# A change to a kernel

A Trainium2 kernel in Tile. Each change is traced through the code before it is run; then its result is given, and at the end why.

## The inputs

From the reference program:

~~~python
kernel_name = 'mk_adj_preln_d4_adj_256_d86bb6'
~~~

The reference program's inputs, by name, type and shape:

~~~text
x: float32 [128, 64, 256]
adj: float32 [64, 64]
L0_gnn_W1: float32 [512, 256]
L0_gnn_b1: float32 [512]
L0_gnn_g1: float32 [512]
L0_gnn_be1: float32 [512]
L0_gnn_W2: float32 [256, 512]
L0_gnn_b2: float32 [256]
L0_gnn_g2: float32 [256]
L0_gnn_be2: float32 [256]
L1_gnn_Wg0: float32 [256, 256]
L1_gnn_bg0: float32 [256]
L1_gnn_Wg1: float32 [256, 256]
L1_gnn_bg1: float32 [256]
L1_gnn_Wih: float32 [4, 1024, 256]
L1_gnn_Whh: float32 [4, 1024, 256]
L1_gnn_bih: float32 [4, 1024]
L1_gnn_bhh: float32 [4, 1024]
L2_gnn_Wqkv: float32 [256, 768]
L2_gnn_Wo: float32 [256, 256]
L3_gnn_W: float32 [256, 768]
~~~

## The kernel

This version passes the check below. Parts that the changes do not touch are left out, as marked.

~~~python
from contextlib import ExitStack
import concourse.bass as bass
import concourse.tile as tile
from concourse import mybir
from concourse.masks import make_identity
from concourse._compat import with_exitstack
F32 = mybir.dt.float32
AF = mybir.ActivationFunctionType
OP = mybir.AluOpType
AX = mybir.AxisListType
P = 128
EPS = 1e-5
# ... lines 13 to 36 left out
):
    nc = tc.nc
    B, T, D = x.shape
    H0 = w1t.shape[1]
    KD = D // P
    KH = H0 // P
    G = 4 * D
    KG = G // P
    SKIP = wih_t.shape[0]
    HEADS = 4
    HD = D // HEADS
    CH = 512
    NJ = CH // P
    NB = CH // T
    NCH = B * T // CH
    SUP = 2
    Q = P // 32
# ... lines 54 to 56 left out
    const = ctx.enter_context(tc.tile_pool(name="const", bufs=1))
    res = ctx.enter_context(tc.tile_pool(name="res", bufs=1))
    small = ctx.enter_context(tc.tile_pool(name="small", bufs=4))
    def pool(name, bufs, side="left"):
        stack = ExitStack()
        return stack.enter_context(tc.tile_pool(name=name, bufs=bufs, side=side,
# ... lines 63 to 70 left out
    def bank(name, tag="ps"):
        return psum[0][0].tile([P, CH], F32, tag=tag, name=name, bufs=psum[0][1][tag])
# ... lines 73 to 78 left out
        nc.gpsimd.tensor_scalar(dst, src, eps, None, op0=OP.add)
# ... lines 80 to 100 left out
        nc.vector.tensor_scalar(rows, an, dinv, None, op0=OP.mult)
# ... lines 102 to 117 left out
        ps = bank(f"idle_{name}")
        for i in range(n):
            nc.tensor.transpose(ps[:, :P], ident, ident)
    def ln_stats(src, name, tiles=range(NJ)):
# ... lines 122 to 141 left out
    def ln_apply(dst, src, mv, rstd, name, tiles=range(NJ), by_pool=False):
# ... lines 143 to 164 left out
        banks = [bank(f"agg{e}_{name}").rearrange("p (k j t) -> p k j t", j=NJ, t=T) for e in range(2)]
# ... lines 166 to 183 left out
    def to_tokens(src, name):
        banks = [bank(f"at{h}_{name}") for h in range(NJ // 2)]
        for j in range(NJ):
            for k in range(KD):
                f = j % 2 * D + k * P
                nc.tensor.transpose(banks[j // 2][:, f : f + P], src(k, j), ident)
        return banks
    dram = ctx.enter_context(tc.tile_pool(name="dram", bufs=4, space=bass.MemoryType.DRAM))
    def put(mid, name, tag="far", bufs=12):
        far = dram.tile([P, Q, CH * KD // Q], F32, tag=tag, name=f"far_{name}", bufs=bufs)
        nc.sync.dma_start(far, mid)
        return far
    def get(dst, far):
        src = far.rearrange("(a t) b n -> b t a n", a=Q)
        for b in range(Q):
            nc.sync.dma_start(dst[b * 32 : (b + 1) * 32], src[b])
    def reorder(dst, far, pairs):
        for i in range(2):
            for e in range(2):
                q = 2 * i + e if pairs else 2 * e + i
                v = far.rearrange("(x y n) (z r) d -> x y n z (r d)", x=2, y=2, r=2)
# ... lines 205 to 214 left out
    def add_squares(dst, base, src):
        for h in range(2):
            q = slice(h * Q // 2, (h + 1) * Q // 2)
            def part(a):
                return a.rearrange("p j (k q c) -> p q (j k) c", k=KD, q=Q)[:, q]
            nc.vector.tensor_add(part(dst), part(base), src[:, q].rearrange("p q (n c) -> p q n c", c=32))
    def bn_steps(stats, bn, pool, name, biased):
        n = stats.shape[1]
        mv = pool.tile([P, n, 2], F32, name=f"mv_{name}")
        sc = pool.tile([P, n], F32, name=f"sc_{name}")
        sh = pool.tile([P, n], F32, name=f"sh_{name}")
        for m in range(n):
            one = slice(m, m + 1)
            nc.vector.bn_aggr(mv[:, m, :], stats[:, m, :, :].rearrange("p c s -> p (c s)"))
            rsqrt(sc[:, one], mv[:, m, 1:2], EPS)
            yield
            if not biased:
                nc.vector.tensor_add(mv[:, m, 0:1], mv[:, m, 0:1], bn[:, 0, one])
            nc.vector.tensor_mul(sc[:, one], sc[:, one], bn[:, 1, one])
            nc.vector.tensor_mul(sh[:, one], mv[:, m, 0:1], sc[:, one])
            nc.vector.tensor_sub(sh[:, one], bn[:, 2, one], sh[:, one])
            if not biased:
                nc.vector.scalar_tensor_tensor(sh[:, one], bn[:, 0, one], sc[:, one], sh[:, one],
                                               op0=OP.mult, op1=OP.add)
            yield sc, sh
    def differences(engine, dst, b11, b12, b21, b22, third=None):
        t1, t2, t3, t4 = dst
        return [lambda: engine.tensor_tensor(t1, b12, b11, OP.subtract),
                lambda: ((third or engine).tensor_tensor(t3, b22, b12, OP.subtract),
                         engine.tensor_tensor(t2, b22, t1, OP.subtract)),
                lambda: engine.tensor_tensor(t4, b21, t2, OP.subtract)]
    GATES = (0, 2, 3, 1)
# ... lines 247 to 254 stand in the diff
    w0, close_w0 = pool("w0", 1)
    l0, close_l0 = pool("l0", 2)
    setup, close_setup = pool("setup", 1, "right")
    w1_sb = w0.tile([P, KD, H0], F32, name="w1_sb")
    st1 = w0.tile([P, KH, NCH, 6], F32, name="st1")
    z1, z1whole, h1, hs, aggs = {}, {}, {}, {}, {}
    xts, shifts = {}, {}
    halves2 = [slice(0, CH // 2), slice(CH // 2, CH)]
    def load0(c):
        if c < NCH:
            xts[c] = l0.tile([P, NJ, D], F32, tag="xt", name=f"xt_{c}", bufs=3)
# ... lines 266 to 268 left out
    def shift0(c, late):
        for mv, rstd in late:
            nmr = small.tile([P, NJ], F32, tag=f"ln_nmr{NJ}", name=f"nmr_a{c}")
            nc.gpsimd.tensor_tensor(nmr, mv[:, :, 0], rstd, OP.mult)
            nc.gpsimd.tensor_scalar(nmr, nmr, -1.0, None, op0=OP.mult)
            shifts[c] = rstd, nmr
    def apply0(c, *tiles):
        if c >= NCH:
            return
        if c not in hs:
            hs[c] = l0.tile([P, NJ, D], F32, tag="h", name=f"h_{c}")
        rstd, nmr = shifts[c]
        for j in tiles:
            nc.scalar.activation(hs[c][:, j, :], xts[c][:, j, :], AF.Relu, bias=nmr[:, j : j + 1],
                                 scale=rstd[:, j : j + 1])
    def aggregate0(c, by_both=True):
        aggs[c] = l0.tile([P, KD, CH], F32, tag="agg", name=f"agg_{c}")
        dst = aggs[c].rearrange("p k (j e t) -> p e (k j) t", e=2, t=T)
        for e, ps in enumerate(aggregate(hs.pop(c), ahat_t, f"a{c}")):
            if by_both and e == 0:
                nc.vector.tensor_copy(dst[:, e], ps)
            else:
                nc.scalar.copy(dst[:, e], ps)
    def new_z1(c):
        lo = res.tile([P, KD, CH], F32, tag=f"r{c}", name=f"z1a_{c}")
        hi = z1b.tile([P, KH - KD, CH], F32, tag=f"z{c}", name=f"z1b_{c}")
# ... lines 295 to 299 left out
    def block1(c, m, agg):
        ps = bank(f"z1_{c}_{m}")
# ... lines 302 to 304 left out
        nc.scalar.copy(z1[c][m], ps)
    class Seven1:
        def __init__(self, c):
            self.c, self.banks = c, {}
            agg = aggs.pop(c)
            b = {(k, j): agg[:, k, halves2[j]] for k in range(KD) for j in range(2)}
            t = l0b.tile([P, KH, CH], F32, tag="h1", name=f"t1_{c}").rearrange("p k n -> p (k n)")
# ... lines 312 to 316 left out
        def product(self, kind, tag):
            first = tag not in self.banks
            if first:
                self.banks[tag] = bank(f"{tag}1_{self.c}")
            for i in range(2):
                if kind in (1, 2, 4):
                    m, k = {1: (0, 0), 2: (0, 1), 4: (1, 1)}[kind]
                    w = w1_sb[:, k, (2 * m + i) * P : (2 * m + i + 1) * P]
                else:
                    w = w1_sums[:, {5: 0, 6: 1, 7: 2, 3: 3}[kind], i * P : (i + 1) * P]
                nc.tensor.matmul(self.banks[tag][:, i * CH // 2 : (i + 1) * CH // 2], w, self.at[kind],
                                 start=first and not i, stop=True, skip_group_check=True)
        def part(self, m, j):
            return z1whole[self.c][m][:, :, halves2[j]]
        def ps(self, tag):
            return self.banks[tag].rearrange("p (i n) -> p i n", i=2)
        def copy(self, m, j, tag):
            nc.scalar.copy(self.part(m, j), self.ps(tag))
# ... lines 335 to 343 left out
        banks = {(c, m): bank(f"z2_{c}_{m}") for c in chunks for m in range(KD)}
# ... lines 345 to 355 left out
    class Seven2:
# ... lines 357 to 370 left out
        def product(self, kind, tag):
            first = tag not in self.banks
            if first:
                self.banks[tag] = bank(f"{tag}2_{self.c}")[:, : CH // 2]
            for k in range(KH // 2):
                if kind in (1, 2, 4):
                    m, i = {1: (0, 0), 2: (0, 1), 4: (1, 1)}[kind]
                    w = w2_sb[:, i * KH // 2 + k, m * P : (m + 1) * P]
                else:
                    w = w2_sums[:, {5: 0, 6: 1, 7: 2, 3: 3}[kind], k, :]
                right = self.at[kind] if hasattr(self, "at") else self.b[{1: (0, 0), 2: (1, 0)}[kind]]
                nc.tensor.matmul(self.banks[tag], w, right[:, k, :], start=first and not k, stop=True,
                                 skip_group_check=True)
        def part(self, m, j):
            return z2[self.c][:, m, halves2[j]]
        def copy(self, m, j, tag):
            nc.scalar.copy(self.part(m, j), self.banks[tag])
# ... lines 388 to 391 left out
    with tc.manual_schedule(engines={mybir.EngineType.PE, mybir.EngineType.DVE,
# ... lines 393 to 404 left out
        for c in range(2):
            hs[c] = l0.tile([P, NJ, D], F32, tag="h", name=f"h_{c}")
# ... lines 407 to 411 left out
        parts = [range(2 * i, 2 * i + 2) for i in range(2)]
# ... lines 413 to 415 left out
        an = setup.tile([P, P], F32, name="an")
# ... lines 417 to 434 left out
        for m in range(KH):
            if 2 * m == KH:
                aggregate0(1)
                hs[2] = l0.tile([P, NJ, D], F32, tag="h", name="h_2")
# ... lines 439 to 458 left out
    with tc.manual_schedule(engines={mybir.EngineType.PE, mybir.EngineType.DVE,
# ... lines 460 to 464 left out
        for _ in range(NJ):
# ... lines 466 to 485 left out
        more = sums_of(w2_sums, w2_sb.rearrange("p (i k) (m f) -> p i m k f", i=2, m=KD))
        for c in range(2, NCH - 1):
# ... lines 488 to 519 left out
            if c > 6 and more:
                more.pop(0)()
            if z:
                stats1(c - 1, 2, 3)
            a.product(6, "X")
            a.copy(0, 1, "X")
            apply0(c + 2, 3)
            a.product(3, "Y")
# ... lines 528 to 530 left out
        agg = aggs.pop(c)
        for m in range(KH):
            if not m:
                a.product(7, "X")
                a.add(1, 1, "X")
                stats1(c - 1, 0, 1)
            if m == 1:
                a.product(4, "X")
                a.copy(1, 0, "X")
# ... lines 540 to 544 left out
            else:
                sc1, sh1 = next(steps1)
# ... lines 547 to 551 left out
            next(steps1)
        sc1, sh1 = next(steps1)
# ... lines 554 to 556 left out
    with tc.manual_schedule(engines={mybir.EngineType.PE}):
        banks = product2([0, 1], True)
        close_l0()
        stage, close_stage = pool("stage", 1)
        wqkv_sb = stage.tile([P, KD, 3 * D], F32, name="wqkv_sb")
        wo_sb = stage.tile([P, KD, D], F32, name="wo_sb")
        bg0_sb = stage.tile([P, D], F32, name="bg0_sb")
        bg1_sb = const.tile([P, D], F32, name="bg1_sb")
        wg1_st = stage.tile([P, KD, D], F32, name="wg1_st")
        nc.sync.dma_start(wqkv_sb, wqkv.rearrange("(k p) f -> p k f", p=P))
        nc.sync.dma_start(wo_sb, wo.rearrange("(k p) f -> p k f", p=P))
# ... lines 568 to 570 left out
        wt = stage.tile([P, 3 * KD, D], F32, name="wt")
        c1 = stage.tile([P, KD, P], F32, name="c1")
        def weight_transposes(blocks):
            for f in blocks:
                ps = bank(f"wt_{f}")
                for k in range(KD):
# ... lines 577 to 582 stand in the diff
                nc.tensor.matmul(ps[:, :P], bg0_sb[:, m * P : (m + 1) * P], adjt_bd, start=True,
                                 stop=True)
# ... lines 585 to 618 stand in the diff
        sevens = {c: Seven2(c) for c in range(2, NCH - 1)}
# ... lines 620 to 628 stand in the diff
                for f in a.sums:
                    f()
                for m in range(KD):
                    result2(0, m, banks[0, m])
            if b:
                b.relu(0)
            if z:
                z.product(7, "X")
# ... lines 637 to 639 left out
            a.product(1, "X")
            a.copy(0, 0, "X")
            if z:
                z.stats(0)
            a.product(5, "Y")
            a.copy(1, 1, "Y")
# ... lines 646 to 651 left out
            if z:
                z.product(4, "X")
                z.copy(1, 0, "X")
# ... lines 655 to 659 left out
                z.stats(1)
            a.product(6, "X")
            a.copy(0, 1, "X")
            if b:
                b.sums[1]()
            else:
# ... lines 666 to 673 stand in the diff
                b.sums[2]()
            if c in (3, 4):
                for m in range(KD):
                    stats2(c - 3, m)
        weight_transposes(range(2))
        a.product(7, "X")
# ... lines 680 to 682 left out
        a.product(4, "X")
        a.copy(1, 0, "X")
        a.stats(1)
    tc.no_sync_barrier()
    with tc.manual_schedule(engines={mybir.EngineType.PE}):
        c = NCH - 1
        banks = product2([c], False)
        for m in range(KD):
            nc.vector.bn_stats(st2[:, m, c, :], banks[c, m])
            nc.scalar.copy(z2[c][:, m, :], banks[c, m])
        *_, (sc2, sh2) = bn_steps(st2, bn2_sb, const, "bn2", False)
# ... lines 694 to 699 left out
    w1, close_w1 = pool("w1", 1)
    l1, close_l1 = pool("l1", 2)
    l1r, close_l1r = pool("l1r", 2, "right")
    wg0_sb = w1.tile([P, KD, D], F32, name="wg0_sb")
    wg1_sb = w1.tile([P, KD, D], F32, name="wg1_sb")
    nc.sync.dma_start(wg0_sb, wg0.rearrange("(k p) f -> p k f", p=P))
    nc.sync.dma_start(wg1_sb, wg1.rearrange("(k p) f -> p k f", p=P))
    bias = const.tile([P, SKIP, KG], F32, name="bias")
# ... lines 708 to 717 stand in the diff
        for _ in range(min(n, len(coming))):
            p, q = coming.pop(0)
            wsets[p, q] = w1.tile([P, 15, P], F32, tag="wset", name=f"wset_{p}_{q}", bufs=6)
            nc.sync.dma_start(wsets[p, q], wfar[p, q])
    hTs = {}
    def scaled(y, c, m):
        one = slice(m, m + 1)
        if c == 0 and not m or c == 1:
            nc.scalar.activation(y[:, m, :], z2[c][:, m, :], AF.Identity, bias=sh2[:, one],
                                 scale=sc2[:, one])
        else:
            nc.vector.tensor_scalar(y[:, m, :], z2[c][:, m, :], sc2[:, one], sh2[:, one],
                                    op0=OP.mult, op1=OP.add)
    def conv_tile(c):
        t = l1.tile([P, KD * CH], F32, tag="cv", name=f"cv_{c}", bufs=2)
        return t.rearrange("p (k n) -> p k n", k=KD), t.rearrange("p (j d) -> p j d", d=D)
    def by_batch(agg):
        return agg.rearrange("p k (j e t) -> p e (k j) t", e=2, t=T)
    def product_v(c, agg):
        banks = [bank(f"v1_{c}_{m}") for m in range(KD)]
# ... lines 738 to 742 left out
    def bounded(v, banks):
        for m in range(KD):
            nc.vector.tensor_tensor(v[:, m, :].rearrange("p (j n) -> p j n", n=P),
                                    banks[m].rearrange("p (j n) -> p j n", n=P),
                                    nc1[:, m, None, :].to_broadcast([P, NJ, P]), OP.max)
    def product_u(c, v):
        banks = [bank(f"u1_{c}_{t}").rearrange("p (j d) -> p j d", d=D) for t in range(NJ // 2)]
# ... lines 750 to 754 left out
    def biased(u, banks):
        for t, ps in enumerate(banks):
            nc.vector.tensor_add(u[:, 2 * t : 2 * t + 2, :], ps, c2[:, None, :].to_broadcast([P, 2, D]))
    def to_hT(c, e, ps):
        hT = hTs[c // SUP].rearrange("p k (t i j e) -> p i e k j t", i=SUP, j=NJ, e=2)[:, c % SUP]
        for k in range(KD):
            nc.scalar.activation(hT[:, e, k], ps.rearrange("p (k j) t -> p k j t", k=KD)[:, k], AF.Relu)
    def first_convolutions(c):
# ... lines 763 to 767 left out
        banks = to_tokens(lambda k, j: y[:, k, j * P : (j + 1) * P], f"b{c}")
        yield
        xs[c] = res.tile([P, NJ, D], F32, tag=f"r{c}", name=f"xs_{c}")
        parts, stats = [range(2 * i, 2 * i + 2) for i in range(2)], []
        for i, ps in enumerate(banks):
            t = slice(2 * i, 2 * i + 2)
            nc.vector.tensor_add(xs[c][:, t, :], xt[:, t, :], ps.rearrange("p (j d) -> p j d", d=D))
            stats.append(ln_stats(xs[c], f"b{c}{i}", parts[i]))
            if not i:
                yield
        for i, part in enumerate(parts):
            ln_apply(h, xs[c], *stats[i], f"b{c}{i}", part)
            yield
        for e, ps in enumerate(aggregate(h, adjt_bd, f"b{c}")):
            if e:
                nc.scalar.copy(by_batch(y)[:, e], ps)
            else:
                nc.vector.tensor_copy(by_batch(y)[:, e], ps)
        yield
        v = early[:, SUP + c]
        bounded(v, product_v(c, y))
        yield
        biased(h, product_u(c, v))
        yield
        for e, ps in enumerate(aggregate(h, adjt_bd, f"c{c}")):
            to_hT(c, e, ps)
        yield
    def convolutions(c):
# ... lines 796 to 798 left out
        mid = res.tile([P, Q, CH * KD // Q], F32, tag=f"r{c}", name=f"ym_{c}")
# ... lines 800 to 803 left out
        far = put(mid, f"y{c}")
        dst = y.rearrange("p k (q n) -> p (k q) n", q=2)
        get(dst, far)
        xs[c] = res.tile([P, NJ, D], F32, tag=f"r{c}", name=f"xs_{c}")
        nc.sync.dma_start(xs[c], xr[c])
        yield
        add_squares(xs[c], xs[c], dst)
        yield
        stats = ln_stats(xs[c], f"b{c}")
        yield
        yield from apply_halves(h, xs[c], stats, f"b{c}")
        banks = aggregate(h, adjt_bd, f"b{c}")
        yield
        for e, ps in enumerate(banks):
            nc.vector.tensor_copy(by_batch(y)[:, e], ps)
        yield
        banks = product_v(c, y)
        yield
        bounded(y, banks)
        yield
        banks = product_u(c, y)
        yield
        biased(h, banks)
        yield
        banks = aggregate(h, adjt_bd, f"c{c}")
        yield
        for e, ps in enumerate(banks):
# ... lines 831 to 837 stand in the diff
        m = n // 2
        bs = bias[:, p - 1, :]
        odd = nw % 2
        inner = nb // 2 if odd else nb
        def cols(s):
            return slice(s, s + (nw - 1) * p + 1, p)
        def tokens(k, s, j):
            v = hv[:, k, cols(s), :]
            if odd:
                return v[:, :, j * inner : (j + 1) * inner]
            return v[:, j * nw // 2 : (j + 1) * nw // 2, :]
        def folded(t):
            return t.rearrange("p (a b) -> p a b", b=inner)
        def columns_of(t):
            return t.rearrange("p (j a b) -> p j a b", j=2, b=inner)
        def natural(t):
            if odd:
                return t.rearrange("p a (j b) -> p j a b", j=2)
# ... lines 856 to 863 stand in the diff
            nc.scalar.activation(gate(q, c, part), src, AF.Tanh if q == 2 else AF.Sigmoid,
                                 bias=bs[:, q * KD + c : q * KD + c + 1])
        halves = [slice(0, m), slice(m, n)]
        every = slice(0, n)
        def new_state(s, c, part):
            if s < p - 1:
                nc.vector.tensor_mul(hn[:, c, part], gate(3, c, part), gate(2, c, part))
            elif part == every:
                nc.vector.tensor_mul(natural(hv[:, c, cols(s), :]), columns_of(gate(3, c)),
                                     columns_of(gate(2, c)))
            else:
                j = halves.index(part)
                nc.vector.tensor_mul(tokens(c, s, j), folded(gate(3, c, part)),
                                     folded(gate(2, c, part)))
        def operands_x(s):
            t = l1.tile([P, 7 * (T // 3) * NB], F32, tag="xd", name=f"xd_{name}_{s}", bufs=2)
            t = [folded(t[:, i * m : (i + 1) * m]) for i in range(7 if odd else 4)]
            b = {(k, j): tokens(k, s, j) for k in range(KD) for j in range(2)}
            for f in differences(nc.gpsimd, t[:4], b[0, 0], b[0, 1], b[1, 0], b[1, 1]):
                f()
            o = dict(zip((5, 6, 7, 4), t))
            for i, (kind, kj) in enumerate(((1, (0, 0)), (2, (1, 0)), (3, (1, 1)))):
                if odd:
# ... lines 887 to 902 stand in the diff
            for q in qs:
                for c in range(KD):
                    nc.scalar.activation(
                        columns_of(gate(q, c)),
                        natural(banks[q, c][:, :n].rearrange("p (w b) -> p w b", b=nb)),
                        AF.Tanh if q == 2 else AF.Sigmoid, bias=bs[:, q * KD + c : q * KD + c + 1])
# ... lines 909 to 943 stand in the diff
                self.banks, self.of = {}, {1: "x", 6: "x", 7: "x", 4: "x", 5: "y", 2: "z", 3: "z"}
            def psum(self, kind):
                return self.banks[self.of[kind]][:, m:n] if kind == 3 else self.banks[self.of[kind]][:, :m]
            def product(self, kind, parts="xh"):
                tag = self.of[kind]
                for part in parts:
                    first = tag not in self.banks
                    if first:
                        self.banks[tag] = bank(f"{tag}{self.q}_{name}_{self.s}", tag)
                    i = "xh".index(part)
                    nc.tensor.matmul(folded(self.psum(kind)), wsets[p, self.q][:, BLOCKS[kind][i], :],
                                     (ox[self.s] if part == "x" else oh)[kind], start=first,
                                     stop=(part == "h"), skip_group_check=True)
            def copy(self, kind):
                nc.scalar.copy(gate(self.q, kind // 5, halves[kind // 5]), self.psum(kind))
            def add(self, dst, a, kind):
                nc.vector.tensor_add(gate(self.q, *dst), gate(self.q, *a), self.psum(kind))
            def c11(self):
                self.add((0, halves[0]), (0, halves[0]), 2)
            def u4(self):
                self.add((0, halves[1]), (1, halves[1]), 6)
            def c12(self):
                self.add((0, halves[1]), (0, halves[1]), 3)
            def c22(self):
                self.add((1, halves[1]), (1, halves[1]), 7)
            def act(self, part):
                if part == 0:
                    act(self.q, 0, every, gate(self.q, 0))
                elif part == 1:
                    act(self.q, 1, halves[1], gate(self.q, 1, halves[1]))
                else:
                    act(self.q, 1, halves[0], self.psum(4))
        def each(us, *fs):
            for f in fs:
                for u in us:
                    f(u)
        def pe(kind, parts="xh"):
# ... lines 981 to 987 stand in the diff
            last = s == p - 1
            B = [Unit(q, s) for q in (1, 3)]
            if not last:
                ox[s + 1] = operands_x(s + 1)
            each(A, pe(5, "h"), do("copy", 5), pe(1), do("copy", 1), pe(3, "h"), pe(6, "x"), pe(6, "h"),
                 pe(2, "h"), do("u4"), do("c11"), do("c12"))
            each(B, pe(5), do("copy", 5))
            each(A, do("act", 0), pe(7), do("c22"), do("act", 1))
            each(B[:1], pe(3), pe(2))
            each(A, pe(4), do("act", 2))
            if last:
                load_sets(2)
            nc.gpsimd.tensor_mul(gates[:, 0, :, :n], gates[:, 0, :, :n], gates[:, 2, :, :n])
            each(B[1:], pe(3), pe(2))
            each(B, pe(1), do("copy", 1))
            yield
            each(B, pe(6))
            A = [] if last else [Unit(q, s + 1) for q in (0, 2)]
            each(A, pe(5, "x"))
            def cell(c, part):
                nc.vector.tensor_mul(cells[:, c, part], cells[:, c, part], gate(1, c, part))
                nc.vector.tensor_add(cells[:, c, part], cells[:, c, part], gate(0, c, part))
                nc.scalar.activation(gate(2, c, part), cells[:, c, part], AF.Tanh)
            if last:
# ... lines 1012 to 1015 left out
                cell(0, every)
            else:
                for u in B:
                    each([u], do("u4"), do("c11"), do("c12"), do("act", 0))
                cell(0, every)
                each(B, pe(7), do("c22"))
            each(B, do("act", 1))
            each(A[:1], pe(3, "x"), pe(2, "x"))
            new_state(s, 0, every)
            if not last:
                dh[0]()
            each(A[1:], pe(3, "x"), pe(2, "x"))
            each(B, pe(4))
            B[0].act(2)
            cell(1, halves[1])
            B[1].act(2)
            cell(1, halves[0])
            new_state(s, 1, halves[1])
            if not last:
                dh[1]()
            new_state(s, 1, halves[0])
            if last:
                load_sets(2)
            else:
                dh[2]()
            yield
    def residual(c, hT):
        i = c % SUP
        mid = l1r.tile([P, Q, CH * KD // Q], F32, tag="g", name=f"hm_{c}", bufs=3)
        for k in range(KD):
            for e in range(2):
                nc.vector.transpose(
                    mid.rearrange("p (e h) (j k c) -> p k e j h c", e=2, j=NJ, k=KD)[:, k, e],
                    hT[:, k, :].rearrange("p (h t i j e) -> p i e j h t", h=Q // 2, i=SUP, j=NJ,
                                          e=2)[:, i, e])
        far = put(mid, f"h{c}")
        yield
        dst = hT[:, i, :].rearrange("p (q n) -> p q n", q=Q)
        get(dst, far)
# ... lines 1055 to 1075 stand in the diff
    def step(f):
        steps[f.__name__] = f
    def norm(c, l):
        st[c, "n" + l] = ln_stats(xs[c], f"n{l}_{c}")
    def apply(c, l, h):
        st[c, "h" + l] = h
        ln_apply(h, xs[c], *st.pop((c, "n" + l)), f"n{l}_{c}")
# ... lines 1083 to 1086 left out
    def to_pairs(c):
        far = put(xs[c], f"n{c}")
        yield
        reorder(xs[c], far, True)
        yield
    def ahead(c):
        yield from to_pairs(c)
        stats = ln_stats(xs[c], f"n2_{c}")
        yield
        h = l1r.tile([P, NJ, D], F32, tag="g", name=f"h2_{c}", bufs=3)
        yield from apply_halves(h, xs[c], stats, f"n2_{c}")
        mid = l1r.tile([P, Q, CH * KD // Q], F32, tag="g", name=f"nm_{c}", bufs=3)
        channel_squares(mid, h)
        far2[c] = put(mid, f"n2{c}", tag=f"n2{c}", bufs=1)
        yield
    def load2(c, hT):
# ... lines 1103 to 1113 stand in the diff
    tc.no_sync_barrier()
    with tc.manual_schedule(engines={mybir.EngineType.PE, mybir.EngineType.DVE, mybir.EngineType.Pool,
                                     mybir.EngineType.SP}):
        new_hT(0)
        early = l1.tile([P, 4, KD, CH], F32, tag="gates", name="early", bufs=1)
        convs = {c: (convolutions if c >= SUP else first_convolutions)(c) for c in range(NCH)}
        aheads = {c: ahead(c) for c in range(NCH - SUP)}
        for n, i in enumerate(START):
            if n == 5:
                nc.vector.tensor_add(c2, c2_ps[:, :D], bg1_sb)
                nc.vector.tensor_add(bias, bias, bias2)
            for at, fill, name in ((6, 16, "d"), (9, 6, "e"), (10, 6, "f")):
                if n == at:
                    keep_busy(fill, name)
            next(convs[i])
# ... lines 1129 to 1132 left out
    with tc.manual_schedule(engines={mybir.EngineType.PE, mybir.EngineType.DVE, mybir.EngineType.Pool,
                                     mybir.EngineType.Activation, mybir.EngineType.SP}):
        last = NCH // SUP - 1
        for sc in range(last + 1):
            todo = {}
            def units(places, unit):
                for n in places:
                    todo.setdefault(n, []).append(unit)
            if sc > 1:
                units(LATE[:2], aheads[sc * SUP - 3])
            if sc < last:
                for i in range(SUP):
                    units((CONV if sc else FIRST)[i], convs[(sc + 1) * SUP + i])
                new_hT(sc + 1)
            if sc:
                for i in range(SUP):
                    units(RESIDUAL[i], residual((sc - 1) * SUP + i, hTs[sc - 1]))
            else:
                units([0], convs[1])
            if sc > 1:
                units(LATE[2:], aheads[sc * SUP - 3])
            if sc:
# ... lines 1155 to 1161 stand in the diff
                if sc == last and n in IDLE:
                    keep_busy(IDLE[n], f"l{n}")
                if sc == last and n == 8:
                    new_hT(sc + 1)
                    for c in range(SUP):
                        load2(c, hTs[sc + 1][:, c, :].rearrange("p (q n) -> p q n", q=Q))
            assert not todo
    close_l1()
    close_w1()
# ... lines 1171 to 1176 stand in the diff
        for t in pairs:
            ps = bank(f"v_{name}_{t}").rearrange("p (j d) -> p j d", d=D)
            for i in range(2):
                j = 2 * t + i
                for k in range(KD):
                    nc.tensor.matmul(ps[:, i, :], hT[:, k, j, :], w[:, k, first : first + D], start=(k == 0),
                                     stop=(k == KD - 1))
            nc.scalar.copy(dst[:, 2 * t : 2 * t + 2, :], ps)
    def project_t(m, hT, w, name):
        ps = bank(f"p{m}_{name}")
# ... lines 1187 to 1190 left out
    def shifted(s, n, name):
        mx = small.tile([P, n], F32, tag=f"mx{n}", name=f"mx_{name}")
        nc.vector.tensor_reduce(mx, s, AX.X, OP.max)
        nc.gpsimd.tensor_tensor(s, s, mx[:, :, None].to_broadcast([P, n, T]), OP.subtract)
    def sums(s, n, name):
        sm = small.tile([P, n], F32, tag=f"sm{n}", name=f"sm_{name}")
        nc.vector.tensor_reduce(sm, s, AX.X, OP.add)
        return sm
    def divided(s, sm, n, name):
        rs = small.tile([P, n], F32, tag=f"rs{n}", name=f"rs_{name}")
        nc.vector.reciprocal(rs, sm)
        nc.vector.tensor_mul(s, s, rs[:, :, None].to_broadcast([P, n, T]))
    def transposed(dst, src, n, name):
        for b in range(0, n, NJ):
            w = min(n - b, NJ)
            ps = bank(f"tr_{name}_{b}")
            for i in range(w):
                nc.tensor.transpose(
                    ps[:, i * P : (i + 1) * P],
                    src[:, 2 * (b + i) : 2 * (b + i) + 2, :].rearrange("p r t -> p (r t)"), ident)
            d = dst[:, b : b + w, :].rearrange("p j n -> p (j n)")
            nc.scalar.copy(d, ps[:, : w * P])
    def columns(j, e):
        b = (j // 2 * 2 + e) * 2 + j % 2
        return slice(b * T, (b + 1) * T)
# ... lines 1216 to 1219 left out
    for l in "23":
# ... lines 1221 to 1223 left out
        steps["chan" + l] = lambda c, l=l: transposes(
            c, l, l2.tile([P, KD, CH], F32, tag="hT", name=f"hT{l}_{c}", bufs=1))
    steps["load2"] = lambda c: load2(
        c, l2.tile([P, Q, CH * KD // Q], F32, tag="hT2", name=f"hT2_{c}"))
    @step
    def q2(c):
        st[c, "q2"] = q = l2.tile([P, KD, CH], F32, tag="q", name=f"q2_{c}")
        hT = st[c, "hT2"]
        nc.scalar.copy(q[:, 0, :], project_t(0, hT, wqk_sb, f"q2_{c}"))
        st[c, "q2b"] = project_t(1, hT, wqk_sb, f"q2_{c}")
# ... lines 1234 to 1245 left out
        ps = bank(f"s2_{c}")[:, : NJ * T].rearrange("p (j t) -> p j t", t=T)
# ... lines 1247 to 1270 left out
        ps = [bank(f"o2_{c}_{r}").rearrange("p (h d) -> p h d", d=D) for r in range(2)]
# ... lines 1272 to 1300 left out
        ps = project_t(KD * k + m, st[c, "hT3"], w3_sb, f"{'qk'[k]}3_{c}")
# ... lines 1302 to 1311 left out
        l3.append(pool.tile([P, 2, 4, P], F32, tag="ws", name="ws3", bufs=1))
        a = w3_sb[:, :, : 2 * D].rearrange("p k (i m f) -> p k m i f", i=2, m=KD)
        d = l3[1].rearrange("p i s f -> p s i f")
        for dst, x, y, op in ((0, a[:, 0, 1], a[:, 1, 1], OP.add), (1, d[:, 0], a[:, 0, 0], OP.subtract),
                              (2, a[:, 0, 0], a[:, 0, 1], OP.subtract),
                              (3, a[:, 1, 0], d[:, 1], OP.subtract)):
# ... lines 1318 to 1328 left out
        first = (c, tag) not in st
# ... lines 1330 to 1393 left out
        ps = [bank(f"s3_{c}_{r}").rearrange("p (t m j k) -> p t m j k", m=KD, j=2, k=T)
              for r in range(2)]
# ... lines 1396 to 1409 left out
        s, sv, ps = scores(c)
# ... lines 1411 to 1434 left out
        for hd in range(HEADS):
# ... lines 1436 to 1443 left out
        ps = [bank(f"o3_{c}_{r}").rearrange("p (t d) -> p t d", d=D) for r in range(2)]
# ... lines 1445 to 1450 left out
        for r, ps in enumerate(st.pop((c, "o3"))):
# ... lines 1452 to 1461 left out
    def halves(f):
# ... lines 1463 to 1486 left out
        ps = bank(f"tr_3{t}_{c}")
# ... lines 1488 to 1553 left out
def kernel(**inputs):
# ... lines 1555 to 1582 left out
    for name, v in device.items():
        v = np.ascontiguousarray(v)
        arrays[f"in_{name}_dram"] = v
        args.append(nc.dram_tensor(f"in_{name}_dram", v.shape, mybir.dt.from_np(v.dtype),
                                   kind="ExternalInput").ap())
# ... lines 1588 to 1592 left out
~~~

## The check

Each version is built for the chip and then run in the instruction-level simulator with its race detector on. The run must end, and the outputs must be finite and agree with the reference within bounds. A version can fail by a data race, a semaphore race, a deadlock, NaN or inf, wrong values, a read of memory that it has not written, or a refusal by the build. The simulator fills memory that was never written with NaN and refuses most reads of bytes that still belong to an earlier tile. Tile gives a tile its slot at its first write; tiles of one tag take their slots in the order in which the code first writes them, while other ready work may be reordered; a deadlock over slots is found when the kernel is built.

## Change 1, to the kernel above

~~~diff
--- before.py
+++ after.py
@@ -247,8 +247,6 @@
     wfar = {}
     st2 = const.tile([P, KD, NCH, 6], F32, name="st2")
     z2 = {}
-    wqk_sb = const.tile([P, KD, D], F32, name="wqk_sb")
-    wvo_sb = const.tile([P, KD, D], F32, name="wvo_sb")
     nc1 = const.tile([P, KD, P], F32, name="nc1")
     c2 = const.tile([P, D], F32, name="c2")
     z1b, close_z1b = pool("z1b", 1)
@@ -577,6 +575,8 @@
                     nc.tensor.transpose(ps[:, k * P : (k + 1) * P],
                                         wqkv_sb[:, k, f * P : (f + 1) * P], ident)
                 nc.vector.tensor_copy(wt[:, f, :], ps[:, :D])
+        products = [wqkv_sb[:, :, i * D : (i + 1) * D] for i in range(2)]
+        products_far = dram.tile([P, KD, 2 * D], F32, tag="wqv", name="wqv_far", bufs=1)
         def weight_products():
             for m in range(KD):
                 ps = bank(f"c1_{m}")
@@ -585,34 +585,47 @@
                 nc.scalar.copy(c1[:, m, :], ps[:, :P])
                 nc.scalar.mul(nc1[:, m, :], ps[:, :P], -1.0)
             for a in range(KD):
-                for dst, lhs, rhs in ((wqk_sb, 0, wt[:, KD : 2 * KD, :]), (wvo_sb, 2 * KD, wo_sb)):
+                for dst, lhs, rhs in ((products[0], 0, wt[:, KD : 2 * KD, :]),
+                                      (products[1], 2 * KD, wo_sb)):
                     ps = bank(f"wp_{a}_{lhs}")
                     for f in range(KD):
                         nc.tensor.matmul(ps[:, :D], wt[:, lhs + f, a * P : (a + 1) * P],
                                          rhs[:, f, :], start=(f == 0), stop=(f == KD - 1))
                     nc.scalar.copy(dst[:, a, :], ps[:, :D])
+            nc.sync.dma_start(products_far, wqkv_sb[:, :, : 2 * D])
             ps = bank("c2")
             for k in range(KD):
                 nc.tensor.matmul(ps[:, :D], c1[:, k, :], wg1_st[:, k, :], start=(k == 0),
                                  stop=(k == KD - 1))
             return ps
-        def weight_sums(p, q):
-            w = stage.tile([P, 16, P], F32, tag="ws", name=f"ws_{p}_{q}", bufs=2)
-            for i, src in enumerate((wih_t, whh_t)):
+        def weight_sums(p, *sources):
+            n = len(sources)
+            name = "_".join(f"{p}{q}" for _, q in sources)
+            w = stage.tile([P, 16, P], F32, tag="ws", name=f"ws_{name}", bufs=2)
+            for i, (src, q) in enumerate(sources):
                 nc.sync.dma_start(
                     w[:, 8 * i : 8 * i + 4, :].rearrange("p (k c) f -> p k (c f)", k=KD),
                     src[p - 1].rearrange("(k p) f -> p k f", p=P)[:, :, q * D : (q + 1) * D])
             yield
-            v = w.rearrange("p (i b) f -> p i b f", i=2)
+            v = w.rearrange("p (i b) f -> p i b f", i=2)[:, :n]
             for dst, a, b, op in ((4, 1, 3, OP.add), (5, 4, 0, OP.subtract), (6, 0, 1, OP.subtract),
                                   (7, 2, 5, OP.subtract)):
                 nc.gpsimd.tensor_tensor(v[:, :, dst], v[:, :, a], v[:, :, b], op)
-            far = dram.tile([P, 15, P], F32, tag=f"ws{p}{q}", name=f"wfar_{p}_{q}", bufs=1)
-            nc.sync.dma_start(far[:, :9], w[:, :9])
-            nc.sync.dma_start(far[:, 9:], w[:, 10:])
-            wfar[p, q] = far
+            if p == 1:
+                for i, (_, q) in enumerate(sources):
+                    far = dram.tile([P, 7, P], F32, tag=f"ws{p}{q}", name=f"wfar_{p}_{q}", bufs=1)
+                    nc.sync.dma_start(far[:, :1], w[:, 8 * i : 8 * i + 1])
+                    nc.sync.dma_start(far[:, 1:], w[:, 8 * i + 2 : 8 * i + 8])
+                    wfar[p, q] = far
+            else:
+                far = dram.tile([P, 15, P], F32, tag=f"ws{p}{q}", name=f"wfar_{p}_{q}", bufs=1)
+                nc.sync.dma_start(far[:, :9], w[:, :9])
+                nc.sync.dma_start(far[:, 9:], w[:, 10:])
+                wfar[p, q] = far
             yield
-        wanted = [(p, q) for p in range(2, SKIP + 1) for q in GATES]
+        wanted = [(p, (wih_t, q), (whh_t, q)) for p in range(2, SKIP + 1) for q in GATES]
+        wanted[6:6] = [(1, (wih_t, GATES[0]), (wih_t, GATES[1]))]
+        wanted[7:7] = [(1, (wih_t, GATES[2]))]
     tc.no_sync_barrier()
     with tc.manual_schedule(engines={mybir.EngineType.PE, mybir.EngineType.DVE,
                                      mybir.EngineType.Activation, mybir.EngineType.Pool}):
@@ -620,9 +633,9 @@
         sevens[2].relu(2, 3, 0, 1)
         for c in range(2, NCH - 1):
             a, b, z = sevens[c], sevens.get(c + 1), sevens.get(c - 1)
-            weights = weight_sums(*wanted.pop(0)) if wanted else None
-            if weights:
-                next(weights)
+            weights = [weight_sums(*wanted.pop(0)) for _ in range(1 + (len(wanted) == 7)) if wanted]
+            for w in weights:
+                next(w)
             a.product(2, "Z")
             if c == 2:
                 a.begin()
@@ -666,8 +679,8 @@
                 new_h1(c + 1)
                 for k in range(KH):
                     relu2(c + 1, k)
-            if weights:
-                next(weights)
+            for w in weights:
+                next(w)
             a.product(3, "Y")
             a.add(0, 1, "Y")
             if b:
@@ -708,10 +721,9 @@
     bias2 = const.tile([P, SKIP, KG], F32, name="bias2")
     nc.sync.dma_start(bias, bih)
     nc.sync.dma_start(bias2, bhh)
-    wih1 = w1.tile([P, KD, 3, D], F32, name="wih1")
+    wih1 = w1.tile([P, 3, 7, P], F32, name="wih1")
     for i, q in enumerate(GATES[:3]):
-        nc.sync.dma_start(wih1[:, :, i, :],
-                          wih_t[0].rearrange("(k p) f -> p k f", p=P)[:, :, q * D : (q + 1) * D])
+        nc.sync.dma_start(wih1[:, i], wfar[1, q])
     coming = [(p, q) for _ in range(NCH // SUP) for p in range(2, SKIP + 1) for q in GATES]
     wsets = {}
     def load_sets(n):
@@ -831,7 +843,7 @@
             to_hT(c, e, ps)
             yield
     BLOCKS = {1: (0, 8), 2: (2, 9), 3: (7, 14), 4: (3, 10), 5: (4, 11), 6: (5, 12), 7: (6, 13)}
-    def lstm(p, hv, sets, name):
+    def lstm(p, hv, name):
         nb = hv.shape[3]
         nw = hv.shape[2] // p
         n = nb * nw
@@ -856,8 +868,8 @@
             return t.rearrange("p (j a) b -> p j a b", j=2)
         gates = l1.tile([P, 4, KD, CH], F32, tag="gates", name=f"gates_{name}", bufs=1)
         cells = l1.tile([P, KD, CH], F32, tag="cell", name=f"cell_{name}", bufs=1)
-        hn = None if p == 1 else l1.tile([P, KD, CH], F32, tag="hs", name=f"hs_{name}", bufs=1)
-        hd = None if p == 1 else l1.tile([P, 4, CH // 2], F32, tag="hd", name=f"hd_{name}", bufs=1)
+        hn = l1.tile([P, KD, CH], F32, tag="hs", name=f"hs_{name}", bufs=1)
+        hd = l1.tile([P, 4, CH // 2], F32, tag="hd", name=f"hd_{name}", bufs=1)
         def gate(q, c, part=slice(0, n)):
             return gates[:, q, c, part]
         def act(q, c, part, src):
@@ -887,16 +899,11 @@
                     nc.gpsimd.tensor_copy(t[4 + i], b[kj])
                 o[kind] = t[4 + i] if odd else b[kj]
             return o
-        if p > 1:
-            b = {(k, j): hn[:, k, halves[j]] for k in range(KD) for j in range(2)}
-            dh = differences(nc.vector, [hd[:, i, :m] for i in range(4)], b[0, 0], b[0, 1], b[1, 0], b[1, 1])
-            oh = {i: folded(a) for i, a in {1: b[0, 0], 2: b[1, 0], 3: b[1, 1], 4: hd[:, 3, :m],
-                                            5: hd[:, 0, :m], 6: hd[:, 1, :m], 7: hd[:, 2, :m]}.items()}
-            ox = {1: operands_x(1)}
-        def block(q, c, k):
-            if p == 1:
-                return wih1[:, k, GATES.index(q), c * P : (c + 1) * P]
-            return wsets[p, q][:, 2 * k + c, :]
+        b = {(k, j): hn[:, k, halves[j]] for k in range(KD) for j in range(2)}
+        dh = differences(nc.vector, [hd[:, i, :m] for i in range(4)], b[0, 0], b[0, 1], b[1, 0], b[1, 1])
+        oh = {i: folded(a) for i, a in {1: b[0, 0], 2: b[1, 0], 3: b[1, 1], 4: hd[:, 3, :m],
+                                        5: hd[:, 0, :m], 6: hd[:, 1, :m], 7: hd[:, 2, :m]}.items()}
+        ox = {1: operands_x(1)}
         banks = {(q, c): bank(f"g{q}_{name}_{c}", tag) for q, tag in ((0, "y"), (2, "z"), (3, "x"))
                  for c in range(KD)}
         def first_acts(*qs):
@@ -909,35 +916,23 @@
         def first_cell(c):
             nc.vector.tensor_mul(cells[:, c, :n], gate(0, c), gate(2, c))
             nc.scalar.activation(gate(2, c), cells[:, c, :n], AF.Tanh)
-        for i, w in enumerate(sets):
-            products = [(q, c, k) for q in GATES[:3] for c in range(KD) for k in range(KD)]
-            if p > 1:
-                products.sort(key=lambda o: o[2])
-            for at, (q, c, k) in enumerate(products):
-                if i == len(sets) - 1 and at == (8 if p == 1 else 6):
-                    if p == 1:
-                        first_acts(0, 2)
-                        first_cell(0)
-                        first_cell(1)
-                    yield
-                nc.tensor.matmul(
-                    banks[q, c][:, :n].rearrange("p (w b) -> p w b", b=nb)[:, w, :], block(q, c, k),
-                    hv[:, k, w.start * p : (w.stop - 1) * p + 1 : (w.step or 1) * p, :],
-                    start=(k == 0), stop=(k == KD - 1))
-        if p == 1:
-            first_acts(3)
-        else:
-            first_acts(0, 2)
-            first_cell(0)
-            first_acts(3)
-            first_cell(1)
+        products = [(q, c, k) for k in range(KD) for q in GATES[:3] for c in range(KD)]
+        for at, (q, c, k) in enumerate(products):
+            if at == 6:
+                yield
+            nc.tensor.matmul(
+                banks[q, c][:, :n].rearrange("p (w b) -> p w b", b=nb), wsets[p, q][:, 2 * k + c, :],
+                hv[:, k, : (nw - 1) * p + 1 : p, :], start=(k == 0), stop=(k == KD - 1))
+        first_acts(0, 2)
+        first_cell(0)
+        first_acts(3)
+        first_cell(1)
         for c in range(KD):
             new_state(0, c, every)
-            if p > 1 and not c:
+            if not c:
                 dh[0]()
-        if p > 1:
-            dh[1]()
-            dh[2]()
+        dh[1]()
+        dh[2]()
         class Unit:
             def __init__(self, q, s):
                 self.q, self.s = q, s
@@ -981,7 +976,7 @@
             return lambda u: u.product(kind, parts)
         def do(f, *a):
             return lambda u: getattr(u, f)(*a)
-        A = [Unit(q, 1) for q in (0, 2)] if p > 1 else []
+        A = [Unit(q, 1) for q in (0, 2)]
         each(A, pe(5, "x"), pe(3, "x"), pe(2, "x"))
         yield
         for s in range(1, p):
@@ -1055,21 +1050,107 @@
         yield
         add_squares(xs[c], xs[c], dst)
         yield
+    KINDS1 = {1: 0, 2: 1, 4: 2, 5: 3, 6: 4, 7: 5, 3: 6}
+    def single(b, m, name, yields):
+        wide = b[0, 0].shape[1:]
+        gates = l1.tile([P, 4, KD, CH], F32, tag="gates", name=f"gates_{name}", bufs=1)
+        cells = l1.tile([P, KD, CH], F32, tag="cell", name=f"cell_{name}", bufs=1)
+        more = l1.tile([P, KD, CH], F32, tag="hs", name=f"hs_{name}", bufs=1)
+        bs = bias[:, 0, :]
+        def folded(a):
+            return a.rearrange("p (a b) -> p a b", b=wide[1]) if len(wide) > 1 else a
+        def at(g, c, j):
+            return (more if j else cells)[:, c, :m] if g == 2 else gates[:, 2 * g + j, c, :m]
+        t = []
+        for i in range(4 * m // (2 * CH)):
+            part = l1.tile([P, 7 * (T // 3) * NB], F32, tag="xd", name=f"xd_{name}_{i}", bufs=2)
+            t += [folded(part[:, a : a + m]) for a in range(0, 2 * CH, m)]
+        for f in differences(nc.gpsimd, t, b[0, 0], b[0, 1], b[1, 0], b[1, 1]):
+            f()
+        right = {1: b[0, 0], 2: b[1, 0], 3: b[1, 1], 4: t[3], 5: t[0], 6: t[1], 7: t[2]}
+        ys, xs_ = [[bank(f"{n}_{name}_{g}", tag) for g, tag in enumerate(tags)]
+                   for n, tags in (("y1", "yyz"), ("x1", "zxx"))]
+        def ps(g, kind):
+            return (ys if kind in (2, 5, 3) else xs_)[g][:, :m]
+        def product(kind):
+            for g in range(3):
+                nc.tensor.matmul(folded(ps(g, kind)), wih1[:, g, KINDS1[kind], :], right[kind],
+                                 start=kind in (2, 5, 1), stop=True, skip_group_check=True)
+        def act(g, c, j, src=None):
+            q = GATES[g]
+            nc.scalar.activation(at(g, c, j), at(g, c, j) if src is None else src,
+                                 AF.Tanh if q == 2 else AF.Sigmoid,
+                                 bias=bs[:, q * KD + c : q * KD + c + 1])
+        def cell(engine, c, j):
+            engine.tensor_tensor(at(0, c, j), at(0, c, j), at(1, c, j), OP.mult)
+        def tanh(c, j):
+            nc.scalar.activation(at(0, c, j), at(0, c, j), AF.Tanh)
+        def state(c, j):
+            nc.vector.tensor_mul(b[c, j], folded(at(2, c, j)), folded(at(0, c, j)))
+        product(2)
+        for g in range(3):
+            nc.scalar.copy(at(g, 0, 0), ps(g, 2))
+        product(1)
+        for g in range(3):
+                nc.vector.tensor_add(at(g, 0, 0), at(g, 0, 0), ps(g, 1))
+        if 0 in yields:
+            yield
+        product(5)
+        for g in range(3):
+            nc.scalar.copy(at(g, 1, 1), ps(g, 5))
+        act(0, 0, 0)
+        act(1, 0, 0)
+        cell(nc.gpsimd, 0, 0)
+        act(2, 0, 0)
+        product(6)
+        for g in range(3):
+            nc.scalar.copy(at(g, 0, 1), ps(g, 6))
+        tanh(0, 0)
+        if 1 in yields:
+            yield
+        product(3)
+        for g in range(3):
+            nc.vector.tensor_add(at(g, 0, 1), at(g, 0, 1), ps(g, 3))
+        act(0, 0, 1)
+        act(1, 0, 1)
+        cell(nc.gpsimd, 0, 1)
+        act(2, 0, 1)
+        state(0, 0)
+        product(7)
+        for g in range(3):
+            nc.vector.tensor_add(at(g, 1, 1), at(g, 1, 1), ps(g, 7))
+        tanh(0, 1)
+        act(0, 1, 1)
+        act(1, 1, 1)
+        if 2 in yields:
+            yield
+        state(0, 1)
+        cell(nc.vector, 1, 1)
+        act(2, 1, 1)
+        product(4)
+        tanh(1, 1)
+        act(0, 1, 0, ps(0, 4))
+        act(1, 1, 0, ps(1, 4))
+        cell(nc.vector, 1, 0)
+        act(2, 1, 0, ps(2, 4))
+        tanh(1, 0)
+        state(1, 1)
+        state(1, 0)
+        if 3 in yields:
+            yield
     def lstms(sc, hT):
         hv = hT.rearrange("p k (t b) -> p k t b", t=T)
-        for p in range(1, SKIP + 1):
-            if p > 1:
-                parts = [hv]
-            elif sc:
-                parts = [hv[:, :, i * T // 2 : (i + 1) * T // 2, :] for i in range(2)]
-            else:
-                parts = [hv[:, :, :, i * NB : (i + 1) * NB] for i in range(SUP)]
-            nw = parts[0].shape[2] // p
-            sets = [slice(0, nw)]
-            if p == 2 and sc:
-                sets = [slice(0, nw // 2), slice(nw // 2, nw)]
-            for i, part in enumerate(parts):
-                yield from lstm(p, part, sets, f"{sc}_{p}_{i}")
+        def views(part):
+            return {(k, j): part(hv[:, k, j * T // 2 : (j + 1) * T // 2, :]) for k in range(KD)
+                    for j in range(2)}
+        if sc:
+            yield from single(views(lambda a: a.rearrange("p t b -> p (t b)")), CH, f"{sc}_1", range(4))
+        else:
+            for i in range(SUP):
+                yield from single(views(lambda a: a[:, :, i * NB : (i + 1) * NB]), CH // 2, f"{sc}_1_{i}",
+                                  (1, 3))
+        for p in range(2, SKIP + 1):
+            yield from lstm(p, hv, f"{sc}_{p}")
     def new_hT(sc):
         hTs[sc] = l1r.tile([P, KD, SUP * CH], F32, tag="hT", name=f"hT_{sc}")
     st, steps = {}, {}
@@ -1103,11 +1184,11 @@
         get(hT, far2[c])
         st[c, "hT2"] = hT.rearrange("p a (k n) -> p k a n", k=KD)
     RESIDUAL = (0, 2, 3), (1, 3, 5)
-    CONV = (1, 2, 3, 3, 4, 4, 5, 6, 7, 8, 9, 10, 10), (3, 5, 6, 7, 8, 11, 12, 13, 14, 15, 16, 17, 18, 20)
-    BEGUN = 20
+    CONV = (4, 4, 5, 6, 7, 8, 9, 10, 10), (4, 6, 7, 8, 9, 11, 12, 13, 14, 15, 16, 17, 18, 20)
+    BEGUN = 13, 15, 16, 17, 18
     FIRST = (0, 2, 3, 4, 4, 5, 6, 7, 8, 9, 10, 11, 12, 12), (3, 6, 7, 8, 8, 13, 14, 15, 16, 17, 18, 19, 20, 20)
     AHEAD = (4, 5, 10, 12, 14, 18), (6, 7, 21)
-    LATE = 1, 1, 3
+    LATE = 4, 5, 6
     IDLE = {5: 4, 7: 18, 9: 10, 13: 14, 15: 8}
     FINAL = (4, 5, 10, 12, 12, 14), (6, 7, 11, 14, 14, 16)
     START = (0, 1, 0, 0, 0, 1, 0, 1, 1, 0, 0, 1, 1, 0, 1)
@@ -1155,7 +1236,7 @@
                 for i in range(SUP):
                     units((FINAL if sc == last else AHEAD)[i], aheads[(sc - 1) * SUP + i])
             if sc + 1 < last:
-                units([BEGUN], convs[(sc + 2) * SUP])
+                units(BEGUN, convs[(sc + 2) * SUP])
             for n, _ in enumerate(lstms(sc, hTs[sc])):
                 for u in todo.pop(n, ()):
                     next(u)
@@ -1171,6 +1252,9 @@
     banks_of("psum2", ps=8)
     w2p, close_w2 = pool("w2", 1)
     l2, close_l2 = pool("l2", 2)
+    wqv_sb = w2p.tile([P, KD, 2 * D], F32, name="wqv_sb")
+    nc.sync.dma_start(wqv_sb, products_far)
+    wqk_sb, wvo_sb = wqv_sb[:, :, :D], wqv_sb[:, :, D:]
     w3_sb = w2p.tile([P, KD, 3 * D], F32, name="w3_sb")
     nc.sync.dma_start(w3_sb, w3.rearrange("(k p) f -> p k f", p=P))
     def project_v(dst, hT, w, first, name, pairs=range(NJ // 2)):
~~~

### Trace

1. Hunks in order.
 - `wqk_sb` and `wvo_sb` leave `const`.
 - `products` views `wqkv_sb` columns 0 to 511, and `products_far` is a DRAM tile. `weight_products` writes its results into those views and stores them.
 - `weight_sums` takes a source list. For p=1 it writes `wfar[1, q]`, `[P, 7, P]`, in DRAM. `wanted` gains two entries.
 - The Seven2 loop steps a list of generators.
 - `wih1` becomes `[P, 3, 7, P]`, loaded from `wfar[1, q]`.
 - `lstm` drops p=1.
 - `single` uses tags gates, cell, hs, xd and PSUM tags x, y, z.
 - `lstms`, `CONV`, `BEGUN` and `LATE` change.
 - `wqv_sb` in `w2p` is loaded from `products_far`.

2. Sizes. The printed patterns fit D=256, KD=2, T=64, NB=8. Old yields per superchunk were 2+2 for p=1, then 1+1+2(p-1) per later p: 4, 6, 8. Places reach 21, so 22 yields are needed and SKIP=4. Then `wanted` is 12+2=14.

3. Do the generators cover `wanted`? One trip takes two entries, when `len(wanted) == 7`, so 14 entries need 13 trips. `range(2, NCH - 1)` has 13 trips at NCH=16, which also fits the old 12 entries. The eighth trip pops entry 7 (`GATES[2]`, one source) and entry 8; entry 6 goes one trip earlier. Each generator gets two `next` calls and has two yields. Tag ws has two slots. The double trip needs both, and both previous tiles had their stores traced in earlier trips. No cycle forms.

4. Are the p=1 blocks right? Blocks 0 to 3 are loaded per source, and 4 to 7 are made on Pool from SBUF. With n=1, `v[:, :1]` keeps the op inside blocks 0 to 7. The stores put block 0 at 0 and blocks 2 to 7 at 1 to 6. `BLOCKS` gives first-source blocks 1:0, 2:2, 4:3, 5:4, 6:5, 7:6, 3:7, which become 0, 1, 2, 3, 4, 5, 6, exactly `KINDS1`. The source q values are GATES 0, 2, 3, and `wih1[:, i]` reads those three keys. All seven blocks are written before the load.

5. Does writing `products` destroy weights still wanted? The transposes read `wqkv_sb` into `wt`. The products read `wt` blocks 0 and 1, 2 and 3, 4 and 5, plus `wo_sb`, so all six transposes must precede `weight_products` for the values to have been right before. The loop over `a` reads no `wqkv_sb`. The call site is left out, but this dependency fixes its place. The store covers columns 0 to 511 after all four copies, and Tile orders both it and the later load through the DRAM tile. `wqk_sb` and `wvo_sb` are bound before the printed `q2` is defined.

6. Arithmetic of `single`. y holds P2, which is copied to (0,0); x holds P1, added there: C11=P1+P2. `product(5)` restarts y, and P5 is copied to (1,1). `product(6)` gives x=P1+P6, copied to (0,1). `product(3)` adds into y, so P5+P3 joins (0,1). `product(7)` gives x=P1+P6+P7, added to (1,1); `product(4)` finishes x for (1,0). `Unit` gives C12=P5+P1+P6+P3, C22=P5+P1+P6+P7 and C21=the final x: the same sums.

7. Do the start flags damage a group? The Trainium skill's PSUM page says a first matmul clears the written bits of its whole bank in the quadrants it writes. Each of the six banks holds one output of `[:, :m]`, m at most 512 fp32 = 2 KiB. Only kinds 2, 5 and 1 start; P2 is copied out before 5 restarts y. Kinds 3, 6, 7, 4 land on set bits and add. Tile orders the intermediate reads against the matmuls.

8. PSUM slots. `single` takes y, y, z, then z, x, x: two per tag, as `lstm` does. For sc=0 the second `single` starts after the first's last reads of y (add after 3) and of x (activations after 4). Every release lies earlier in trace order.

9. Operand and gate memory. m=512: 4*512//1024=2 xd tiles, two slices each; m=256: one tile, four slices. Each uses 1024 of 1176 elements, giving the four `dst` of `differences`. Kinds 5, 6, 7, 4 map to t[0], t[1], t[2], t[3] as in `operands_x`. Gates use indices 0 to 3; g=2 uses cells for j=0 and more for j=1, written by copies or activations first. Pool reads only SBUF; the PSUM readers are ScalarE and VectorE with one PSUM tensor each.

10. Is hT overwritten while wanted? `state(0, 0)` follows `product(1)`; `state(1, 1)` follows `product(3)`; `state(1, 0)` follows `product(2)`; b[0,1] feeds only `differences`. Tile tracks these WAR dependencies. In sc=0, `convs[1]` finishes at n=0, inside the i=0 `single`, and writes batches 8 to 15; i=0 reads 0 to 7, and i=1 starts after n=1. Could `early` hold the gates slot? The old code also wrote gates through `first_acts` before its first yield, and `early`'s printed reader `product_u` is in an earlier step. Whether lines 763 to 767 use hs or xd is left out.

11. Schedules. `single` yields 4 for sc>0 and 2+2 for sc=0, so the total stays 22. Convolutions print 12 yields besides `apply_halves`, needing 14: 5 `BEGUN` + 9 = 14, lane two 14. Lane zero ends at n=10 (12 in sc=0) and `BEGUN` starts at 13, so of the two cv slots one is free. `BEGUN`'s five steps stop before the first bank. Lane zero uses banks from n=4 to 10, lane one from n=11. `LATE` still gives three steps; the g order is hm, hm, h2, nm, h2, nm over three slots, each predecessor finished earlier in the trace.

12. Remaining `lstm`. The comprehension's order k, q, c equals the old sort; the slice `: (nw - 1) * p + 1 : p` equals the old single set. No use of `sets` or `block` remains in printed lines.

13. Space. `wih1` goes from 6144 to 10752 bytes, +4608; `const` loses 4096. Net +512 bytes while w1 is open. Visible there: w1 60928, res 65536, l1 46272, l1r 28672, together 201408 of about 208 KiB; const and small are partly left out, so the total cannot be formed. The larger printed const tiles (`st2` 768, `nc1`, `c2`, `bg1_sb` 1024 each, both biases 256) total about 4 KiB. In the last phase 4096 bytes move from const to `w2p`.

14. Forecast: no printed line yields a fault. The riskiest access is `wqkv_sb` rewritten by the products, closed by their need for all six `wt` blocks first. The residue is the 512-byte growth and the unseen users of hs and xd. A pass is expected.

Verdict before the run: it passes the check (chance of passing: 80 in 100).

### Result

The version passed the check.

## Why change 1 passed

A near version was refused by the build:

~~~text
AssertionError: tensor_tensor: in0 and in1 cannot both be in PSUM; an instruction reads at most one non-scalar input from PSUM (copy one to SBUF first)
  line 1670, in kernel: kernel_body(tc, *args)
  line 1236, in kernel_body: for n, _ in enumerate(lstms(sc, hTs[sc])):
  line 1146, in lstms: yield from single(views(lambda a: a[:, :, i * NB : (i + 1) * NB]), CH // 2, f"{sc}_1_{i}",
  line 1093, in single: nc.vector.tensor_add(at(g, 0, 0), ps(g, 1), ps(g, 2))
~~~

From that version to this one:

~~~diff
--- before.py
+++ after.py
@@ -1089,7 +1089,9 @@
             nc.vector.tensor_mul(b[c, j], folded(at(2, c, j)), folded(at(0, c, j)))
         product(2)
+        for g in range(3):
+            nc.scalar.copy(at(g, 0, 0), ps(g, 2))
         product(1)
         for g in range(3):
-                nc.vector.tensor_add(at(g, 0, 0), ps(g, 1), ps(g, 2))
+                nc.vector.tensor_add(at(g, 0, 0), at(g, 0, 0), ps(g, 1))
         if 0 in yields:
             yield
@@ -1102,4 +1104,6 @@
         act(2, 0, 0)
         product(6)
+        for g in range(3):
+            nc.scalar.copy(at(g, 0, 1), ps(g, 6))
         tanh(0, 0)
         if 1 in yields:
@@ -1107,5 +1111,5 @@
         product(3)
         for g in range(3):
-            nc.vector.tensor_add(at(g, 0, 1), ps(g, 6), ps(g, 3))
+            nc.vector.tensor_add(at(g, 0, 1), at(g, 0, 1), ps(g, 3))
         act(0, 0, 1)
         act(1, 0, 1)
~~~

The place most easily broken is the first sum in `single`. P2 stands in the bank that `ps(g, 2)` names and P1 in the bank that `ps(g, 1)` names, both PSUM, and C11 is their sum. This version first moves P2 out with `nc.scalar.copy(at(g, 0, 0), ps(g, 2))`, where `at` is an SBUF tile, and then adds `at(g, 0, 0)` and `ps(g, 1)`: one PSUM input. The sum for (0, 1) has the same shape: `nc.scalar.copy(at(g, 0, 1), ps(g, 6))`, then an add with `ps(g, 3)`.

The near version wrote `nc.vector.tensor_add(at(g, 0, 0), ps(g, 1), ps(g, 2))`. The message quotes that line and states the rule: at most one non-scalar input from PSUM. The Trainium skill's PSUM page gives the same limit for VectorE and says that a chip reads the second input as zeros with no error. The near version's add of `ps(g, 6)` and `ps(g, 3)` has the same fault; the build stopped before it.

The copy also comes before `product(5)`, which starts the y bank again, and the copy of `ps(g, 6)` comes before `product(7)` adds to x, so each intermediate is taken in time.

The trace in hindsight. The forecast was right. Steps 6 and 9 decided it: step 6 follows each copy and add, and step 9 states that the readers are "ScalarE and VectorE with one PSUM tensor each", which is the refused rule. Step 10's "`early`'s printed reader `product_u` is in an earlier step" holds, since `START` gives `convs[1]` seven steps and the seventh makes that call, but only the call is printed: `v = early[:, SUP + c]` is passed to `bounded`, which writes it, and to `product_u`, whose reading lines are left out. Steps 5, 10 and 13 rest partly on left-out lines: the call site of `weight_products`, the users of hs and xd, and the unprinted const tiles. The pass settles the doubt about the 512-byte growth and about those users, for the build and the simulator.

To carry over. When matmul partial sums held in several PSUM banks are combined on VectorE, check that each two-tensor instruction takes at most one tensor from PSUM, and that any copy to SBUF precedes the matmul that restarts or adds to that bank.
